# A change to a kernel

A Trainium2 kernel in raw Bass for eight cores. Each change is traced through the code before it is run; then its result is given, and at the end why.

## The inputs

The reference program's inputs, by name, type and shape, before any split over the cores:

~~~text
x: float32 [32, 64, 256]
ctx_2048: float32 [32, 64, 256]
L0_xattn_gamma: float32 [64]
L0_xattn_beta: float32 [64]
L0_xattn_Wq: float32 [512, 64]
L0_xattn_bq: float32 [512]
L0_xattn_Wkv: float32 [1024, 64]
L0_xattn_bkv: float32 [1024]
L0_xattn_Wo: float32 [64, 512]
L0_xattn_bo: float32 [64]
L1_xattn_ln1_w: float32 [256]
L1_xattn_ln1_b: float32 [256]
L1_xattn_ln2_w: float32 [256]
L1_xattn_ln2_b: float32 [256]
L1_xattn_maa_x: float32 [256]
L1_xattn_maa_w: float32 [256]
L1_xattn_maa_k: float32 [256]
L1_xattn_maa_v: float32 [256]
L1_xattn_maa_r: float32 [256]
L1_xattn_maa_g: float32 [256]
L1_xattn_maa_w1: float32 [256, 160]
L1_xattn_maa_w2: float32 [5, 32, 256]
L1_xattn_time_decay: float32 [256]
L1_xattn_decay_w1: float32 [256, 64]
L1_xattn_decay_w2: float32 [64, 256]
L1_xattn_faaaa: float32 [32, 8, 1]
L1_xattn_Wr: float32 [256, 256]
L1_xattn_Wk: float32 [256, 256]
L1_xattn_Wv: float32 [256, 256]
L1_xattn_Wg: float32 [256, 256]
L1_xattn_Wo: float32 [256, 256]
L1_xattn_gn_w: float32 [256]
L1_xattn_gn_b: float32 [256]
L1_xattn_fmaa_k: float32 [256]
L1_xattn_fmaa_r: float32 [256]
L1_xattn_fWk: float32 [256, 256]
L1_xattn_fWr: float32 [256, 256]
L1_xattn_fWv: float32 [256, 256]
~~~

## The kernel

This version passes the check below. Parts that the changes do not touch are left out, as marked.

~~~python
import numpy as np
import concourse.bass as bass
from concourse import mybir
from concourse.alu_op_type import AluOpType as ALU
from contextlib import ExitStack
from typing import Callable, NamedTuple
FP32 = mybir.dt.float32
FR = mybir.dt.float32r
BF16 = mybir.dt.bfloat16
ACT = mybir.ActivationFunctionType
CORES = 8
B_ALL, L, C = 32, 64, 256
B = B_ALL // CORES
P = 128
PAIRS = B // 2
# ... lines 16 to 20 left out
T = B * L
TT = T // P
CT = C // P
HS = 8
MAA = 5
# ... lines 26 to 33 left out
FIELDS = [*[(n, CT) for n in VECTORS],
          ("maa_w1", CT * MAA * MD), ("maa_w2", 4 * C), ("maa_w2g", C), ("decay_w1", CT * DD), ("decay_w2", C),
          *[(n, CT * C) for n in SQUARES],
          ("ones8", P), ("mean8", P), ("centre8", P), ("spread", HS * P), ("gather", HS * P)]
def offsets(fields):
    at, out = 0, {}
    for name, width in fields:
        out[name] = (at, width)
        at += width
    return out, at
OFF, WIDTH = offsets(FIELDS)
OFF0, WIDTH0 = offsets(FIELDS0)
PARTS0 = [0, OFF0["wq"][0], OFF0["wv"][0], WIDTH0]
def build(nc, dram):
    with ExitStack() as es:
        def sb(name, shape, dtype=FP32):
            return es.enter_context(nc.sbuf_tensor(name, shape, dtype))
        def sem(name):
            return es.enter_context(nc.semaphore(name))
        shared = Shared(nc, es, sb, sem)
# ... lines 54 to 82 left out
class Shared:
    def __init__(self, nc, es, sb, sem):
        self.banks = [es.enter_context(nc.psum_tensor(f"bank{b}", [P, 512], FP32)) for b in range(8)]
# ... lines 86 to 94 left out
        self.spread = sb("spread_fr", [P, HS, P], FR)
        self.gn_half = sb("gn_half", [P, 2, CT])
        self.wd = sb("wd", [P, CT, B, L])
        self.a = sb("a", [P, CT * HS, B, L])
        self.xx = sb("xx", [P, CT, T])
# ... lines 100 to 102 left out
    def par(self, name, *dims):
        at, width = OFF[name]
        v = self.params[:, at:at + width]
        return v.rearrange("p (a b) -> p a b", a=dims[0]) if dims else v
    def keep_clock(self, nc, bank, n):
        for _ in range(n):
            nc.tensor.matmul(bank[:, :], self.idle[:, 0:P], self.idle[:, :], start=True, stop=True)
class Norm:
    def __init__(self, sb, sem, name):
# ... lines 112 to 115 left out
        self.xa = sb("xa_" + name, [P, CT, B, L + 1])
        self.sx = sb("sx_" + name, [P, CT, T])
# ... lines 118 to 130 left out
    def inverse_std(self, nc, act, eps, j):
# ... lines 132 to 135 left out
        nc.scalar.activation(self.rstd[:, j:j + 1], self.rstd[:, j:j + 1], ACT.Exp, scale=-0.5)\
            .then_inc(self.rstd_done, 1)
    def normalise(self, nc, dve, X, j):
        dve.wait_ge(self.rstd_done, j + 1)
        nc.vector.tensor_scalar(self.xh[:, j, :], X[:, j, :], self.mom[:, j, 0:1], self.rstd[:, j:j + 1],
                                ALU.subtract, ALU.mult).then_inc(self.normalised, 1)
    def turn(self, nc, pe, banks, ident, tokens):
        for j in tokens:
            pe.wait_ge(self.normalised, j + 1)
            for c in range(CT):
                ins = nc.tensor.transpose(banks[c][:, j * P:(j + 1) * P], self.xh[:, j, c * P:(c + 1) * P],
# ... lines 147 to 149 left out
    def tokens_before(self, c, tokens):
        return by_sample(self.sx[:, c, :])[:, tokens, :], self.xa[:, c, tokens, 0:L], self.xa[:, c, tokens, 1:L + 1]
    def affine(self, nc, act, banks, weight, bias, samples, done=0):
        for c in range(CT):
            act.wait_ge(self.turned, done + c + 1)
            nc.scalar.activation(self.xa[:, c, samples, 1:L + 1], by_sample(banks[c][:, 0:T])[:, samples, :],
                                 ACT.Identity, scale=weight[:, c:c + 1], bias=bias[:, c:c + 1])\
# ... lines 157 to 160 left out
        difference, before, token = self.tokens_before(c, samples)
        nc.vector.tensor_tensor(difference, before, token, ALU.subtract).then_inc(self.diff_done, 1)
def by_sample(t):
    return t.rearrange("p (b l) -> p b l", l=L)
PAIR_SAMPLES = [slice(0, 2), slice(2, 4)]
def low_inputs(nc, dve, shared, pair):
# ... lines 167 to 170 left out
    for c in range(CT):
        dve.wait_ge(N1.diff_done, done + c + 1)
        difference, _, token = N1.tokens_before(c, samples)
        nc.vector.scalar_tensor_tensor(by_sample(shared.xx[:, c, :])[:, samples, :], difference,
                                       shared.par("maa_x")[:, c:c + 1], token, ALU.mult, ALU.add)\
            .then_inc(shared.low_input, 1)
def low_products(nc, pe, shared, pair, low_banks):
    maa_w1 = shared.par("maa_w1", CT)
    for ci in range(CT):
        pe.wait_ge(shared.low_input, CT * pair + ci + 1)
        for bank, cols in zip(low_banks, (slice(0, P), slice(P, P + MD))):
            ins = nc.tensor.matmul(bank, maa_w1[:, ci, cols], shared.xx[:, ci, pair * P:(pair + 1) * P],
# ... lines 183 to 185 left out
def attention(nc, sb, sem, shared, dram):
    banks, X, ident, norm1 = shared.banks, shared.X, shared.ident, shared.norm1
    p0 = sb("params0_sb", [P, WIDTH0])
    def par0(name, *dims):
        at, width = OFF0[name]
        t = p0[:, at:at + width]
# ... lines 192 to 196 left out
    HALF_PAIRS = [(h, copy) for h in range(2) for copy in range(2)]
# ... lines 198 to 200 left out
    spread = sb("spread_sq", [P, PAIRS])
# ... lines 202 to 218 left out
    score_banks = banks[0:3]
    turned = banks[3:5]
    acc = [banks[5][:, s * C:(s + 1) * C] for s in range(2)]
    misc = [banks[6], banks[7]]
    block_mean, block_var = misc[0][:, 0:PAIRS], misc[0][:, PAIRS:2 * PAIRS]
    qk_fold = [b[:, 0:HP * CC].rearrange("p (v c) -> p v c", v=HP) for b in banks[0:2]]
    bias_fold = banks[2][:, 0:2 * HP].rearrange("p (v h) -> p v h", h=2)
    z_fold = [b[:, 0:HP * CC].rearrange("p (v c) -> p v c", v=HP) for b in banks[3:5]]
    def scores(g, h):
        return score_banks[(2 * g + h) % 3]
    def by_head(bank):
        return bank[:, :].rearrange("p (h c) -> p h c", h=H)
    def shape3(bank):
        return bank[:, :].rearrange("p (a n) -> p a n", a=2)
# ... lines 233 to 276 left out
    MISC = [("qq", 0), ("qq", 1), ("qq", 2), ("z", 0), ("qq", 3), ("z", 1),
# ... lines 278 to 291 left out
    def gpsimd(pool):
        pool.wait_ge(loaded0[2], 16)
        nc.gpsimd.tensor_copy(ident[:, :], par0("ident")).then_inc(ident_copied, 1)
        def normalise(g, h):
            s = g % 2
            pool.wait_ge(recip_ready, 2 * g + h + 1)
            for q in range(QT):
                n = 2 * h + q
                row = probs[:, s, h, q, :]
                nc.gpsimd.tensor_scalar(row, row, recip[:, s, n:n + 1], 1.0, ALU.mult, ALU.mult)\
                    .then_inc(norm_ready, 1)
        for g in range(UNITS):
            for h in range(2):
                normalise(g, h)
            if g == UNITS // 2 + 1:
# ... lines 307 to 313 left out
                nc.gpsimd.memset(shared.wd[:, :, :, 0:1], 0.0).then_inc(shared.constants_ready, 1)
                pool.wait_ge(loaded_params, 16)
                at = OFF["gn_w"][0]
                nc.gpsimd.tensor_scalar(shared.gn_half.rearrange("p a c -> p (a c)"),
                                        shared.params[:, at:at + 2 * CT], 0.5, 0.0, ALU.mult, ALU.add)\
                    .then_inc(shared.constants_ready, 1)
            if g > UNITS // 2 and g % 2:
                per_unit = HS // (UNITS // 4)
                first = (g - UNITS // 2) // 2 * per_unit
                for t in range(first, first + per_unit):
                    nc.gpsimd.tensor_copy(shared.spread[:, t, :], shared.par("spread", HS)[:, t, :])\
                        .then_inc(shared.constants_ready, 1)
    def vector(dve):
# ... lines 327 to 339 left out
        nc.vector.tensor_tensor(spread[:, :], offset[:, :], offset[:, :], ALU.mult).then_inc(gn_offsets, 1)
        dve.wait_ge(gn_offsets, 2)
        nc.vector.tensor_tensor(spread[:, :], spread[:, :], var, ALU.add).then_inc(gn_offsets, 1)
        dve.wait_ge(qk_folded, 1)
        nc.vector.tensor_scalar(wqk[:, :, 1, :], qk_fold[1], SCALE, None, ALU.mult).then_inc(wqk_by_dve, 1)
        dve.wait_ge(gn_rstd, 1)
        nc.vector.tensor_scalar(gn_scale[:, :], rstd[:, :], par0("gamma"), None, ALU.mult).then_inc(gn_affine, 1)
        dve.wait_ge(gn_affine, 1)
        nc.vector.tensor_tensor(shift_neg[:, :], gn_scale[:, :], block_mean, ALU.mult).then_inc(gn_affine, 1)
        dve.wait_ge(gn_affine, 2)
        nc.vector.tensor_scalar(gn_shift[:, :], shift_neg[:, :], -1.0, par0("beta"), ALU.mult, ALU.add)\
            .then_inc(gn_affine, 1)
        dve.wait_ge(gn_affine, 3)
        for p in range(PAIRS):
            nc.vector.tensor_scalar(xn[:, p, :], X[:, p, :], gn_scale[:, p:p + 1], gn_shift[:, p:p + 1],
                                    ALU.mult, ALU.add).then_inc(xn_ready, 1)
        dve.wait_ge(bias_folded, 1)
        for h in range(2):
            nc.vector.tensor_scalar(qq_bias[HALF[h], :], bias_fold[HALF[h], :, h], SCALE, None, ALU.mult)\
# ... lines 359 to 404 left out
        for g in range(UNITS):
# ... lines 406 to 422 left out
            if g == 0:
                dve.wait_ge(out_bias_folded, 1)
                nc.vector.tensor_tensor(out_bias[:, :], par0("bo"), banks[5][:, 0:1], ALU.add)\
# ... lines 426 to 437 left out
    def scalar(act):
# ... lines 439 to 446 left out
        nc.scalar.activation(rstd[:, :], rstd[:, :], ACT.Exp, scale=-0.5).then_inc(gn_rstd, 1)
        act.wait_ge(qk_folded, 1)
        nc.scalar.activation(wqk[:, :, 0, :], qk_fold[0], ACT.Copy, scale=SCALE).then_inc(wqk_by_act, 1)
# ... lines 450 to 460 left out
        def take(kind, n):
# ... lines 462 to 466 left out
            else:
                act.wait_ge(z_full, n + 1)
                nc.scalar.copy(z[:, n, 0, :, :], by_head(misc[0])).then_inc(z_by_act, 1)
        def take_pT(g):
# ... lines 471 to 473 left out
            nc.scalar.copy(pT[:, g % 2, 0, :, :], shape3(turned[0])).then_inc(pT_by_act, 1)
# ... lines 475 to 480 left out
        nc.scalar.copy(wz[:, :, 0, :], z_fold[0]).then_inc(wz_by_act, 1)
# ... lines 482 to 501 left out
    def tensor(pe):
# ... lines 503 to 509 left out
        for v in range(HP):
            for h, copy in HALF_PAIRS:
                ins = nc.tensor.matmul(qk_fold[h][HALF[copy], v, :], wq[HALF[h], v, :], wk[HALF[h], v, :],
# ... lines 513 to 515 left out
        nc.tensor.matmul(block_var, block, spread[:, :], start=True, stop=True).then_inc(gn_vars, 1)
# ... lines 517 to 521 left out
        def product(kind, n):
            at = MISC.index((kind, n))
            if at > 0:
                kind_was, n_was = MISC[at - 1]
# ... lines 526 to 572 left out
                    ins = nc.tensor.transpose(turned[h][:, k * C + q * P:k * C + q * P + P],
                                              probs[:, g % 2, h, q, k * P:(k + 1) * P], ident[:, :])
            ins.then_inc(turned_ready, 1)
        def attend(g):
            m, v = divmod(g, HP)
            if g == 0:
                pe.wait_ge(out_bias_ready, 1)
            if v == 0:
                pe.wait_ge(z_by_act, m + 1)
                pe.wait_ge(z_by_dve, m + 1)
                if m > 0:
                    pe.wait_ge(residual_added, m)
            pe.wait_ge(pT_by_act, g + 1)
            pe.wait_ge(pT_by_dve, g + 1)
            for k in range(QT):
                for h in range(2):
                    ins = nc.tensor.matmul(acc[m % 2][HALF[h]], z[:, m, k, 2 * v + h, :], pT[:, g % 2, h, k, :],
                                           start=v == 0 and k == 0, stop=v == HP - 1 and k == QT - 1,
                                           skip_group_check=True)
            ins.then_inc(attended, 1)
        product("qq", 0)
        product("qq", 1)
        score(0)
        product("qq", 2)
        pe.wait_ge(loaded0[2], 16)
        for v in range(HP):
            for h, copy in HALF_PAIRS:
                ins = nc.tensor.matmul(z_fold[h][HALF[copy], v, :], wv[HALF[h], v, :], wo[HALF[h], v, :],
                                       start=True, stop=True)
        ins.then_inc(z_folded, 1)
        for v in range(HP):
            for rows in HALF:
                ins = nc.tensor.matmul(banks[5][rows, 0:1], wo[:, v, :], bv[:, v:v + 1],
                                       start=v == 0, stop=v == HP - 1, skip_group_check=True)
        ins.then_inc(out_bias_folded, 1)
        score(1)
        product("z", 0)
        pe.wait_ge(ident_copied, 1)
        for g in range(UNITS):
            m, v = divmod(g, HP)
            if g + 2 < UNITS:
                score(g + 2)
            if g in IN_SLOT:
                product(*IN_SLOT[g])
            turn(g, 0)
            turn(g, 1)
            if g == 0:
                product("qq", 3)
            if g > 0:
                attend(g - 1)
            if m == B - 1 and v == 0:
                pe.wait_ge(z_by_act, B)
                pe.wait_ge(z_by_dve, B)
                norm1.turn(nc, pe, misc, ident, [0])
        attend(UNITS - 1)
        low_products(nc, pe, shared, 0, low_banks_of(shared, 0))
        shared.keep_clock(nc, banks[0], 7)
    return Layer(sync, gpsimd, vector, scalar, tensor)
def low_banks_of(shared, pair):
    one, two = ((6, 7), (4, 5))[pair]
    return shared.banks[one][:, 0:P], shared.banks[two][0:MD, 0:P]
def rwkv(nc, sb, sem, shared, dram):
    par, banks, X, ident = shared.par, shared.banks, shared.X, shared.ident
    N1, N2, wd, a = shared.norm1, shared.norm2, shared.wd, shared.a
    ones8, mean8, centre8 = par("ones8"), par("mean8"), par("centre8")
    gather = par("gather", HS)
    maa_w1, maa_w2, maa_w2g = par("maa_w1", CT), par("maa_w2", 4), par("maa_w2g")
    decay_w1, decay_w2 = par("decay_w1", CT), par("decay_w2")
    W = {n: par(n, CT) for n in SQUARES}
    vec = {n: par(n) for n in VECTORS}
    low1 = sb("low1", [P, T])
    low2 = sb("low2", [MD, T])
    xj = [sb(f"xj{j}", [P, CT, T]) for j in range(MAA)]
    dh = sb("dh", [DD, T])
    we = sb("we", [P, CT, T])
    r, k, v1, g, uk, own, yd, sq, rstd = (
        sb(n, [P, CT, T]) for n in ("r", "k", "v1", "g", "uk", "own", "yd", "sq", "group_rstd"))
    vhi, vlo = (sb(n, [P, CT, T], FR) for n in ("vhi", "vlo"))
    RING = 6
    LAG = 3
# ... lines 653 to 665 stand in the diff
             "key_relu", "key_squared", "receptance_product", "receptance_tanh", "value_product", "value_gated",
             "output_ready", "stored"]
    S = {n: sem("l1_" + n) for n in names}
    decay_low = banks[6][0:DD, 0:T]
    bank = [bank[:, 0:T] for bank in banks]
    turn1 = y = [bank[0], bank[1]]
    turn2 = [[bank[0], bank[1]], [bank[7], bank[6]]]
    mix_banks = [[bank[2], bank[3]], [bank[0], bank[1]], [bank[2], bank[3]], [bank[0], bank[1]], [bank[0], bank[1]]]
    MIX_BEFORE = {2: 0, 3: 1, 4: 3}
    HALVES = [slice(0, P), slice(P, T)]
# ... lines 676 to 684 stand in the diff
    MIX = ("w", "k", "v", "r", "g")
    SRC = {"w": 0, "k": 1, "v": 2, "r": 3, "g": 4}
    MIXED_BY_POOL = ("k", "r")
# ... lines 688 to 693 stand in the diff
        by_dve = n in RS_BY_DVE
        engine.wait_ge(S["rs_by_dve" if by_dve else "rs_by_pool"], count(n, by_dve))
    def wait_mixed(engine, name):
        by_pool = name in MIXED_BY_POOL
        own = [m for m in MIX if (m in MIXED_BY_POOL) == by_pool]
        engine.wait_ge(S["mixed_by_pool" if by_pool else "mixed_by_dve"], own.index(name) + 1)
    def tiles_by_sample(t):
        return t.rearrange("p c (b l) -> p c b l", b=B)
    def sync(sp):
        for b in range(TT):
            sp.wait_ge(S["output_ready"], sum(1 for piece in VALUES if piece[0] <= b))
            sp.dma_start(dram["out_dram"][b], X[:, b, :]).then_inc(S["stored"], 16)
        sp.wait_ge(S["stored"], 16 * TT)
    def gpsimd(pool):
        for name in MIXED_BY_POOL:
# ... lines 709 to 715 stand in the diff
            if n == 0 or t == 0:
                pool.wait_ge(S["r_taken"], c + 1)
            if n >= RING:
                pool.wait_ge(S["rs_summed"], n - RING + 1)
            nc.gpsimd.tensor_tensor(rs[:, n % RING, :], r[:, c, :], s[:, n % RING, :], ALU.mult)\
                .then_inc(S["rs_by_pool"], 1)
    def vector(dve):
        def mixed(dst, N, weight, c, done, samples):
            nc.vector.scalar_tensor_tensor(by_sample(dst[:, c, :])[:, samples, :],
                                           by_sample(N.sx[:, c, :])[:, samples, :],
                                           vec[weight][:, c:c + 1], N.xa[:, c, samples, 1:L + 1],
                                           ALU.mult, ALU.add).then_inc(done, 1)
        dve.wait_ge(shared.constants_ready, 3 + HS)
        for c in range(CT):
            dve.wait_ge(N1.turned, CT + c + 1)
            nc.vector.tensor_scalar(N1.xa[:, c, PAIR_SAMPLES[1], 1:L + 1], by_sample(turn1[c][:, P:T]),
                                    vec["ln1_w"][:, c:c + 1], vec["ln1_b"][:, c:c + 1], ALU.mult, ALU.add)\
                .then_inc(N1.affine_done, 1)
        low_inputs(nc, dve, shared, 1)
        def add_token(name):
            dve.wait_ge(S["mix_difference"], mix_count(MIX.index(name)))
            x = tiles_by_sample(xj[SRC[name]][:, :, :])
            nc.vector.tensor_tensor(x, x, N1.xa[:, :, :, 1:L + 1], ALU.add).then_inc(S["mixed_by_dve"], 1)
        def mix_difference(i, c, half=None):
            name = MIX[i]
            tokens = slice(0, T) if half is None else HALVES[half]
            dve.wait_ge(S["mix_product"], mix_count(i, c, 0 if half == 0 else 1))
            nc.vector.scalar_tensor_tensor(xj[SRC[name]][:, c, tokens], mix_banks[i][c][:, tokens],
                                           vec["maa_" + name][:, c:c + 1], N1.sx[:, c, tokens],
                                           ALU.add, ALU.mult).then_inc(S["mix_difference"], 1)
        def mix_in(i, half=None):
            for c in range(CT):
                mix_difference(i, c, half)
            if MIX[i] not in MIXED_BY_POOL and half != 0:
                add_token(MIX[i])
        for i in range(2):
            mix_in(i, 0)
        for i in range(2):
            mix_in(i, 1)
        for i in range(2, MAA - 1):
            mix_in(i)
        def v_low(c):
            dve.wait_ge(S["v_high"], c + 1)
            nc.vector.tensor_tensor(vlo[:, c, :], v_bank[c], vhi[:, c, :].bitcast(FP32), ALU.subtract)\
                .then_inc(S["v_low"], 1)
        def ruk(c):
            dve.wait_ge(S["r_taken"], c + 1)
            nc.vector.scalar_tensor_tensor(uk[:, c, :], k[:, c, :], vec["faaaa"][:, c:c + 1], r[:, c, :],
                                           ALU.mult, ALU.mult).then_inc(S["ruk_ready"], 1)
        def own_part(c):
            dve.wait_ge(S["ruk_summed"], c + 1)
            dve.wait_ge(S["v_taken"], c + 1)
            nc.vector.tensor_tensor(own[:, c, :], ruk_bank[c], v1[:, c, :], ALU.mult).then_inc(S["own_ready"], 1)
        def gate(c):
# ... lines 770 to 775 stand in the diff
            if n >= RING:
                dve.wait_ge(S["rs_summed"], n - RING + 1)
            nc.vector.tensor_tensor(rs[:, n % RING, :], r[:, c, :], s[:, n % RING, :], ALU.mult)\
                .then_inc(S["rs_by_dve"], 1)
        def step(n):
# ... lines 781 to 795 stand in the diff
            if part == 0:
                dve.wait_ge(S["group_rstd"], c + 1)
                nc.vector.scalar_tensor_tensor(yd[:, c, :], y[c], shared.gn_half[:, 0, c:c + 1],
                                               rstd[:, c, :], ALU.mult, ALU.mult).then_inc(S["scaled"], 1)
            if part == 1:
                dve.wait_ge(S["scaled"], c + 1)
                dve.wait_ge(S["gate_ready"], c + 1)
# ... lines 803 to 811 stand in the diff
                products_with_r(n)
            for between in BETWEEN.get(n, ()):
                between()
        for c in range(CT):
            gate(c)
        for c in range(CT):
            for part in range(2):
                group_norm(c, part)
        def residual(b):
            dve.wait_ge(S["output_product"], b + 1)
            nc.vector.tensor_tensor(X[:, b, :], output_bank[b], X[:, b, :], ALU.add)\
                .then_inc(S["residual_added"], 1)
        residual(0)
        dve.wait_ge(S["residual_added"], 1)
        N2.moments(nc, dve, X, 0)
        residual(1)
        N2.normalise(nc, dve, X, 0)
        dve.wait_ge(S["residual_added"], 2)
        N2.moments(nc, dve, X, 1)
        dve.wait_ge(N2.turned, 2)
        nc.vector.tensor_scalar(N2.xa[:, 1, PAIR_SAMPLES[0], 1:L + 1], by_sample(turn2[0][1][:, 0:P]),
                                vec["ln2_w"][:, 1:2], vec["ln2_b"][:, 1:2], ALU.mult, ALU.add)\
            .then_inc(S["affine_by_dve"], 1)
        def difference(b):
            dve.wait_ge(N2.affine_done, 1 if b == 0 else 1 + CT)
            if b == 0:
                dve.wait_ge(S["affine_by_dve"], 1)
                dve.wait_ge(N2.state_in, 1)
            samples = PAIR_SAMPLES[b]
            nc.vector.tensor_tensor(tiles_by_sample(N2.sx[:, :, :])[:, :, samples, :],
                                    N2.xa[:, :, samples, 0:L], N2.xa[:, :, samples, 1:L + 1],
                                    ALU.subtract).then_inc(N2.diff_done, 1)
        def mixes_of(b):
            dve.wait_ge(N2.diff_done, b + 1)
            for dst, weight, done in ((fk, "fmaa_k", S["key_input"]), (fr, "fmaa_r", S["receptance_input"])):
                for c in range(CT):
                    mixed(dst, N2, weight, c, done, PAIR_SAMPLES[b])
        difference(0)
        N2.normalise(nc, dve, X, 1)
        mixes_of(0)
        difference(1)
        mixes_of(1)
        for b in range(TT):
            dve.wait_ge(S["key_relu"], b + 1)
            nc.vector.tensor_tensor(kk[:, b, :], kk[:, b, :], kk[:, b, :], ALU.mult).then_inc(S["key_squared"], 1)
        def gate_value(n):
            b, cols, bank_cols = VALUES[n]
            dve.wait_ge(S["value_product"], n + 1)
            dve.wait_ge(S["receptance_tanh"], b + 1)
            nc.vector.scalar_tensor_tensor(rr[:, b, cols], rr[:, b, cols], 1.0, bank_cols, ALU.add, ALU.mult)\
                .then_inc(S["value_gated"], 1)
        def add_value(n):
            b, cols, _ = VALUES[n]
            dve.wait_ge(S["value_gated"], n + 1)
            nc.vector.scalar_tensor_tensor(X[:, b, cols], rr[:, b, cols], 0.5, X[:, b, cols], ALU.mult, ALU.add)\
                .then_inc(S["output_ready"], 1)
        gate_value(0)
        add_value(0)
        for part in (gate_value, add_value):
            for n in range(1, len(VALUES)):
                part(n)
    def scalar(act):
        act.preload_act_table(ACT.Tanh)
        for pair in range(PAIRS):
            for n, (low, bank) in enumerate(zip((low1, low2), low_banks_of(shared, pair))):
                act.wait_ge(shared.low_product, 2 * pair + n + 1)
                nc.scalar.activation(low[:, pair * P:(pair + 1) * P], bank, ACT.Tanh).then_inc(S["low_tanh"], 1)
        act.wait_ge(S["decay_low"], 1)
        nc.scalar.activation(dh[:, :], decay_low, ACT.Tanh).then_inc(S["decay_tanh"], 1)
        def take(name, c):
            to, bank = {"k": (k, k_bank), "r": (r, r_bank), "v": (v1, v_bank)}[name]
            act.wait_ge(S[name + "_product"], c + 1)
            if name == "v":
                act.wait_ge(S["v_low"], c + 1)
            nc.scalar.copy(to[:, c, :], bank[c]).then_inc(S[name + "_taken"], 1)
        def take_high_v(c):
            act.wait_ge(S["v_product"], c + 1)
            nc.scalar.copy(vhi[:, c, :], v_bank[c]).then_inc(S["v_high"], 1)
        def decay(c):
            act.wait_ge(S["decay_product"], c + 1)
            nc.scalar.activation(we[:, c, :], decay_bank[c], ACT.Exp, bias=vec["time_decay"][:, c:c + 1])\
                .then_inc(S["decay_rate"], 1)
# ... lines 894 to 912 stand in the diff
            if c == 0:
                act.preload_act_table_set("natural_log_exp_and_others")
            act.wait_ge(S["group_var"], c + 1)
            nc.scalar.activation(rstd[:, c, :], var_bank[c], ACT.Ln, bias=shared.eps[:, 0:1])\
                .then_inc(S["group_log"], 1)
            act.wait_ge(S["group_log"], c + 1)
            nc.scalar.activation(rstd[:, c, :], rstd[:, c, :], ACT.Exp, scale=-0.5).then_inc(S["group_rstd"], 1)
        def affine(b, c):
            act.wait_ge(N2.turned, CT * b + c + 1)
            nc.scalar.activation(N2.xa[:, c, PAIR_SAMPLES[b], 1:L + 1],
                                 by_sample(turn2[b][c][:, b * P:(b + 1) * P]), ACT.Identity,
                                 scale=vec["ln2_w"][:, c:c + 1], bias=vec["ln2_b"][:, c:c + 1])\
                .then_inc(N2.affine_done, 1)
        N2.inverse_std(nc, act, shared.eps, 0)
        affine(0, 0)
        N2.inverse_std(nc, act, shared.eps, 1)
        for c in range(CT):
            affine(1, c)
        act.preload_act_table(ACT.Tanh)
        for b in range(TT):
            act.wait_ge(S["key_product"], b + 1)
            nc.scalar.activation(kk[:, b, :], key_bank[b], ACT.Relu).then_inc(S["key_relu"], 1)
        for b in range(TT):
            act.wait_ge(S["receptance_product"], b + 1)
            nc.scalar.activation(rr[:, b, :], receptance_bank[b], ACT.Tanh, scale=0.5)\
                .then_inc(S["receptance_tanh"], 1)
    def tensor(pe):
        def product(bank, w, src, cols):
            for ci in range(CT):
                ins = nc.tensor.matmul(bank, w[:, ci, cols], src[:, ci, :], start=ci == 0, stop=ci == CT - 1)
            return ins
        def tile(c):
            return slice(c * P, (c + 1) * P)
        N1.turn(nc, pe, turn1, ident, [1])
        def mix(i, half=None):
            j = SRC[MIX[i]]
            tokens = slice(0, T) if half is None else HALVES[half]
            w, src = (maa_w2g[0:MD], low2) if j == 4 else (maa_w2[:, j], low1)
            pe.wait_ge(S["low_tanh"], 1 if half == 0 else 4 if j == 4 else 3)
            for c in range(CT):
                if half == 1:
                    pe.wait_ge(S["mix_difference"], mix_count(i, c, 0))
                if i in MIX_BEFORE:
                    pe.wait_ge(S["mix_difference"], mix_count(MIX_BEFORE[i], c))
                nc.tensor.matmul(mix_banks[i][c][:, tokens], w[:, tile(c)], src[:, tokens],
                                 start=True, stop=True).then_inc(S["mix_product"], 1)
        def project(name, c):
            if c == 0:
                wait_mixed(pe, name)
            if name in ("k", "v") and c == 0:
                pe.wait_ge(S["low_tanh"], 2 * PAIRS)
            if (name, c) == ("k", 1):
                pe.wait_ge(S["k_taken"], 1)
            if (name, c) == ("v", 1):
                pe.wait_ge(S["decay_rate"], 1)
            if (name, c) == ("r", 1):
                pe.wait_ge(S["k_taken"], 2)
            to = {"k": k_bank, "v": v_bank, "r": r_bank}[name][c]
            product(to, W["W" + name], xj[SRC[name]], tile(c)).then_inc(S[name + "_product"], 1)
        def project_decay(c):
            if c == 0:
                pe.wait_ge(S["decay_tanh"], 1)
            else:
                pe.wait_ge(S["r_taken"], 1)
            nc.tensor.matmul(decay_bank[c], decay_w2[0:DD, tile(c)], dh[:, :], start=True, stop=True)\
                .then_inc(S["decay_product"], 1)
# ... lines 979 to 1005 stand in the diff
            wait_rs(pe, n)
            if n == 0:
                pe.wait_ge(S["mix_difference"], mix_count(MAA - 1))
            nc.tensor.matmul(y[c], gather[:, t, :], rs[:, n % RING, :], start=t == 0, stop=t == HS - 1)\
                .then_inc(S["rs_summed"], 1)
        def add_own(c):
            pe.wait_ge(S["own_ready"], c + 1)
            nc.tensor.matmul(y[c], centre8, own[:, c, :], start=False, stop=False)
# ... lines 1014 to 1022 stand in the diff
        pe.wait_ge(N1.affine_done, 2 * CT)
        mix(1, 0)
        mix(0, 1)
        mix(1, 1)
        mix(2)
        wait_mixed(pe, "w")
        for ci in range(CT):
            ins = nc.tensor.matmul(decay_low, decay_w1[:, ci, :], xj[SRC["w"]][:, ci, :],
                                   start=ci == 0, stop=ci == CT - 1)
        ins.then_inc(S["decay_low"], 1)
        mix(3)
        project("v", 0)
        project("k", 0)
        project_decay(0)
        for n in range(VRING):
            spread_v(n)
# ... lines 1039 to 1046 stand in the diff
            for between in BETWEEN.get(n, ()):
                between()
            if n >= LAG:
                sum_rs(n - LAG)
        variance(0)
        add_own(1)
        for n in range(NS - LAG, NS):
            sum_rs(n)
        variance(1)
        def token_product(bank, src, w, done, ready):
            for ci in range(CT):
                pe.wait_ge(ready, ci + 1)
                for b in range(TT):
                    ins = nc.tensor.matmul(bank[b], src[:, ci, b * P:(b + 1) * P], w[:, ci, :],
                                           start=ci == 0, stop=ci == CT - 1)
                    if ci == CT - 1:
                        ins.then_inc(done, 1)
        shared.keep_clock(nc, banks[2], 4)
        token_product(output_bank, yd, W["Wo"], S["output_product"], S["gated"])
        shared.keep_clock(nc, banks[4], 5)
        N2.turn(nc, pe, turn2[0], ident, [0])
        shared.keep_clock(nc, banks[4], 2)
        N2.turn(nc, pe, turn2[1], ident, [1])
        def key(b):
            for c in range(CT):
                for ci in range(CT):
                    if c == 0:
                        pe.wait_ge(S["key_input"], CT * b + ci + 1)
                    ins = nc.tensor.matmul(key_bank[b][:, tile(c)], W["fWk"][:, ci, tile(c)],
                                           fk[:, ci, b * P:(b + 1) * P], start=ci == 0, stop=ci == CT - 1)
            ins.then_inc(S["key_product"], 1)
        def receptance(b):
            pe.wait_ge(S["receptance_input"], CT * (b + 1))
            for ci in range(CT):
                ins = nc.tensor.matmul(receptance_bank[b], fr[:, ci, b * P:(b + 1) * P], W["fWr"][:, ci, :],
                                       start=ci == 0, stop=ci == CT - 1)
            ins.then_inc(S["receptance_product"], 1)
        def value(b, cols, bank_cols):
            pe.wait_ge(S["key_squared"], b + 1)
            for ci in range(CT):
                ins = nc.tensor.matmul(bank_cols, kk[:, b, tile(ci)], W["fWv"][:, ci, cols],
                                       start=ci == 0, stop=ci == CT - 1)
            ins.then_inc(S["value_product"], 1)
        for b in range(TT):
            key(b)
            receptance(b)
        for piece in VALUES:
            value(*piece)
    return Layer(sync, gpsimd, vector, scalar, tensor)
def constants():
    p = np.arange(P)
    head = p[:, None] // HS == p[None, :] // HS
    spread = np.stack([(head & (p[:, None] % HS == t)) for t in range(HS)], 1).astype(np.float32)
    gather = np.stack([(head & (p[None, :] % HS == t)) for t in range(HS)], 1).astype(np.float32)
    gather = gather - head[:, None, :] / np.float32(HS)
    head = head.astype(np.float32)
    return {"ones8": head,
            "mean8": head / np.float32(HS), "centre8": np.eye(P, dtype=np.float32) - head / np.float32(HS),
            "spread": spread.reshape(P, -1), "gather": gather.reshape(P, -1)}
def constants0():
    p = np.arange(P)
    block = (p[:, None] // CC == p[None, :] // CC).astype(np.float32) / np.float32(CC)
    return {"block": block, "ident": np.eye(P, dtype=np.float32)}
def tiles(a):
    return a.reshape(-1, P, a.shape[1]).transpose(1, 0, 2).reshape(P, -1)
def pack0(inputs):
    def l0(name):
        return np.asarray(inputs["L0_xattn_" + name])
    def twice(a):
        return np.concatenate([a, a], 0)
    def by_head(w):
        pairs = w.reshape(HP, 2, CC, -1)
        full = np.zeros((HP, 2, CC, 2, w.shape[1]), w.dtype)
        for h in range(2):
            full[:, h, :, h] = pairs[:, h]
        return tiles(full.reshape(HP * P, -1))
    f = {"wq": tiles(l0("Wq")), "wk": tiles(l0("Wkv")[:HP * P]), "wv": tiles(l0("Wkv")[HP * P:]),
         "bq": by_head(l0("bq")[:, None]), "wo": tiles(np.ascontiguousarray(l0("Wo").T)),
         "bv": l0("bkv")[HP * P:].reshape(HP, P).T,
         "gamma": twice(l0("gamma")[:, None]), "beta": twice(l0("beta")[:, None]), "bo": twice(l0("bo")[:, None]),
         **constants0()}
    return np.ascontiguousarray(np.concatenate([f[name] for name, _ in FIELDS0], 1))
def pack(inputs):
# ... lines 1130 to 1142 left out
    for name in VECTORS:
        f[name] = l1(name).reshape(CT, P).T
    for name in SQUARES:
        f[name] = tiles(l1(name).T)
    return np.ascontiguousarray(np.concatenate([f[name] for name, _ in FIELDS], 1))
def kernel(**inputs):
# ... lines 1149 to 1166 left out
    return np.concatenate([np.asarray(r["out_dram"]).reshape(B, L, C) for r in result.results], 0)
~~~

## The check

Each version is built for the chip and then run in the instruction-level simulator with its race detector on. The run must end, and the outputs must be finite and agree with the reference within bounds. A version can fail by a data race, a semaphore race, a deadlock, NaN or inf, wrong values, a read of memory that it has not written, or a refusal by the build. The simulator fills memory that was never written with NaN and refuses most reads of bytes that still belong to an earlier tile.

## Change 1, to the kernel above

~~~diff
--- before.py
+++ after.py
@@ -653,13 +653,14 @@
     VRING = 2
     s = sb("s", [P, RING, T])
     rs = sb("rs", [P, RING, T])
+    spread_copy = sb("spread_copy", [P, 2, T])
     fk, fr = (sb(n, [P, CT, T]) for n in ("fk", "fr"))
     kk = sb("kk", [P, TT, CT * P])
     rr = sb("rr", [P, TT, C])
     names = ["low_tanh", "mix_product", "mix_difference", "mixed_by_dve", "mixed_by_pool",
              "decay_low", "decay_tanh", "decay_product", "decay_rate", "decay_ready", "k_product", "k_taken",
              "v_product", "v_taken", "v_high", "v_low", "r_product", "r_taken", "ruk_ready", "ruk_summed",
-             "own_ready", "gate_product", "gate_tanh", "gate_ready", "v_spread", "kv_ready", "state_ready",
+             "own_ready", "gate_product", "gate_tanh", "gate_ready", "v_spread", "kv_by_dve", "kv_by_pool", "spread_copied", "decay_placed", "state_ready",
              "rs_by_pool", "rs_by_dve", "rs_summed", "squared", "group_var", "group_log", "group_rstd",
              "scaled", "gated", "output_product", "residual_added", "affine_by_dve",
              "key_input", "receptance_input", "key_product",
@@ -676,9 +677,10 @@
     def mix_count(i, c=CT - 1, half=1):
         return CT * i + c + 1 + (2 * CT if half else 0)
     k_bank, v_bank, decay_bank, r_bank = [bank[7], bank[7]], [bank[4], bank[5]], [bank[5], bank[6]], [bank[6], bank[7]]
-    ruk_bank, gate_bank = [bank[4], bank[4]], [bank[5], bank[6]]
+    ruk_bank, gate_bank = [bank[5], bank[5]], [bank[6], bank[7]]
+    decay_in_psum = [by_sample(banks[4][:, c * T:(c + 1) * T]) for c in range(CT)]
     v_banks = [bank[2], bank[3]]
-    var_bank = [bank[7], bank[4]]
+    var_bank = [banks[5][:, 0:T], banks[5][:, T:2 * T]]
     output_bank = [bank[2], bank[3]]
     key_bank, receptance_bank = [bank[4], bank[5]], [bank[0], bank[1]]
     VALUES = [(0, slice(0, C), bank[2]), (1, slice(0, P), bank[3][:, 0:P]), (1, slice(P, C), bank[4][:, 0:P])]
@@ -688,6 +690,17 @@
     STEPS = [(c, t) for c in range(CT) for t in range(HS)]
     NS = len(STEPS)
     RS_BY_DVE = (NS - 1,)
+    KV_BY_POOL = (3, 6, 9, 12)
+    SPREADS = [0, 1, 3, 2, 4, 6, 5, 7, 9, 8, 10, 12, 11, 13, 14, 15]
+    def spread_bank(n):
+        return v_banks[SPREADS.index(n) % VRING]
+    def kv_before(n):
+        return sum(1 for m in range(n + 1) if m not in KV_BY_POOL)
+    def wait_spread_taken(engine, n):
+        if n in KV_BY_POOL:
+            engine.wait_ge(S["spread_copied"], KV_BY_POOL.index(n) + 1)
+        else:
+            engine.wait_ge(S["kv_by_dve"], kv_before(n))
     def count(step, group):
         return sum(1 for n in range(step + 1) if (n in RS_BY_DVE) == group)
     def wait_rs(engine, n):
@@ -709,7 +722,16 @@
             pool.wait_ge(S["mix_difference"], mix_count(MIX.index(name)))
             x = tiles_by_sample(xj[SRC[name]][:, :, :])
             nc.gpsimd.tensor_tensor(x, x, N1.xa[:, :, :, 1:L + 1], ALU.add).then_inc(S["mixed_by_pool"], 1)
+        def products_with_k(n):
+            c = STEPS[n][0]
+            at = KV_BY_POOL.index(n)
+            pool.wait_ge(S["spread_copied"], at + 1)
+            pool.wait_ge(S["k_taken"], c + 1)
+            nc.gpsimd.tensor_tensor(a[:, n, :, 1:L], by_sample(spread_copy[:, at % 2, :])[:, :, 0:L - 1],
+                                    by_sample(k[:, c, :])[:, :, 0:L - 1], ALU.mult).then_inc(S["kv_by_pool"], 1)
         for n, (c, t) in enumerate(STEPS):
+            if n + 2 in KV_BY_POOL:
+                products_with_k(n + 2)
             if n in RS_BY_DVE:
                 continue
             pool.wait_ge(S["state_ready"], n + 1)
@@ -770,6 +792,10 @@
             dve.wait_ge(S["gate_tanh"], c + 1)
             nc.vector.scalar_tensor_tensor(g[:, c, :], g[:, c, :], 1.0, gate_bank[c], ALU.add, ALU.mult)\
                 .then_inc(S["gate_ready"], 1)
+        def place_decay(c):
+            dve.wait_ge(S["decay_ready"], c + 1)
+            dve.wait_ge(S["v_taken"], 1)
+            nc.vector.tensor_copy(decay_in_psum[c], wd[:, c, :, :]).then_inc(S["decay_placed"], 1)
         def products_with_r(n):
             c = STEPS[n][0]
             dve.wait_ge(S["state_ready"], n + 1)
@@ -781,15 +807,21 @@
             c, t = STEPS[n]
             if t == 0:
                 dve.wait_ge(S["k_taken"], c + 1)
-            dve.wait_ge(S["v_spread"], n + 1)
-            nc.vector.tensor_tensor(a[:, n, :, 1:L], by_sample(v_banks[n % VRING])[:, :, 0:L - 1],
-                                    by_sample(k[:, c, :])[:, :, 0:L - 1], ALU.mult).then_inc(S["kv_ready"], 1)
-            dve.wait_ge(S["kv_ready"], n + 1)
-            if t == 0:
-                dve.wait_ge(S["decay_ready"], c + 1)
+            if n in KV_BY_POOL:
+                dve.wait_ge(S["kv_by_pool"], KV_BY_POOL.index(n) + 1)
+            else:
+                dve.wait_ge(S["v_spread"], SPREADS.index(n) + 1)
+                nc.vector.tensor_tensor(a[:, n, :, 1:L], by_sample(spread_bank(n))[:, :, 0:L - 1],
+                                        by_sample(k[:, c, :])[:, :, 0:L - 1], ALU.mult).then_inc(S["kv_by_dve"], 1)
+                dve.wait_ge(S["kv_by_dve"], kv_before(n))
+            if n == 0:
+                dve.wait_ge(S["decay_ready"], 1)
+            else:
+                dve.wait_ge(S["decay_placed"], c + 1)
             if n >= RING:
                 wait_rs(dve, n - RING)
-            nc.vector.tensor_tensor_scan(s[:, n % RING, :], wd[:, c, :, :].rearrange("p b l -> p (b l)"),
+            factors = wd[:, c, :, :] if n == 0 else decay_in_psum[c]
+            nc.vector.tensor_tensor_scan(s[:, n % RING, :], factors.rearrange("p b l -> p (b l)"),
                                          a[:, n, :, :].rearrange("p b l -> p (b l)"), 0.0,
                                          ALU.mult, ALU.add).then_inc(S["state_ready"], 1)
         def group_norm(c, part):
@@ -803,9 +835,9 @@
                 nc.vector.scalar_tensor_tensor(yd[:, c, :], yd[:, c, :], shared.gn_half[:, 1, c:c + 1],
                                                g[:, c, :], ALU.add, ALU.mult).then_inc(S["gated"], 1)
         v_low(0)
-        BETWEEN = {1: [lambda: mix_difference(MAA - 1, 0)], 2: [lambda: mix_difference(MAA - 1, 1)],
+        BETWEEN = {0: [lambda: place_decay(0)], 1: [lambda: mix_difference(MAA - 1, 0)], 2: [lambda: mix_difference(MAA - 1, 1)],
                    3: [lambda: ruk(0)], 4: [lambda: v_low(1)], 5: [lambda: add_token("g")],
-                   6: [lambda: own_part(0)], 7: [lambda: ruk(1)], 13: [lambda: own_part(1)]}
+                   6: [lambda: place_decay(1)], 7: [lambda: ruk(1)], 8: [lambda: own_part(0)], 13: [lambda: own_part(1)]}
         for n in range(NS):
             step(n)
             if n in RS_BY_DVE:
@@ -894,19 +926,31 @@
             act.wait_ge(S["decay_rate"], c + 1)
             nc.scalar.activation(wd[:, c, :, 1:L], by_sample(we[:, c, :])[:, :, 0:L - 1], ACT.Exp, scale=-1.0)\
                 .then_inc(S["decay_ready"], 1)
+        def copy_spread(n):
+            at = KV_BY_POOL.index(n)
+            act.wait_ge(S["v_spread"], SPREADS.index(n) + 1)
+            if at >= 2:
+                act.wait_ge(S["kv_by_pool"], at - 1)
+            nc.scalar.copy(spread_copy[:, at % 2, :], spread_bank(n)).then_inc(S["spread_copied"], 1)
+        def gate_tanh(c):
+            act.wait_ge(S["gate_product"], c + 1)
+            nc.scalar.activation(g[:, c, :], gate_bank[c], ACT.Tanh, scale=0.5).then_inc(S["gate_tanh"], 1)
         take_high_v(0)
         take("k", 0)
         decay(0)
         take("v", 0)
         take("r", 0)
+        copy_spread(3)
         take("k", 1)
         take_high_v(1)
+        copy_spread(6)
         decay(1)
         take("r", 1)
         take("v", 1)
-        for c in range(CT):
-            act.wait_ge(S["gate_product"], c + 1)
-            nc.scalar.activation(g[:, c, :], gate_bank[c], ACT.Tanh, scale=0.5).then_inc(S["gate_tanh"], 1)
+        copy_spread(9)
+        gate_tanh(0)
+        copy_spread(12)
+        gate_tanh(1)
         for c in range(CT):
             act.wait_ge(S["rs_summed"], (c + 1) * HS)
             nc.scalar.activation(sq[:, c, :], y[c], ACT.Square).then_inc(S["squared"], 1)
@@ -979,27 +1023,27 @@
         def sum_ruk(c):
             pe.wait_ge(S["ruk_ready"], c + 1)
             if c == 0:
-                pe.wait_ge(S["v_taken"], 1)
+                pe.wait_ge(S["v_taken"], 2)
             else:
                 pe.wait_ge(S["own_ready"], 1)
             nc.tensor.matmul(ruk_bank[c], ones8, uk[:, c, :], start=True, stop=True).then_inc(S["ruk_summed"], 1)
         def project_gate(c):
             if c == 0:
                 wait_mixed(pe, "g")
-                pe.wait_ge(S["v_taken"], 2)
+                pe.wait_ge(S["decay_rate"], 2)
             else:
-                pe.wait_ge(S["decay_rate"], 2)
+                pe.wait_ge(S["r_taken"], 2)
             product(gate_bank[c], W["Wg"], xj[SRC["g"]], tile(c)).then_inc(S["gate_product"], 1)
-        def spread_v(n):
+        def spread_v(at):
+            n = SPREADS[at]
             c, t = STEPS[n]
-            if n == 0:
+            if at == 0:
                 pe.wait_ge(S["mix_difference"], mix_count(2))
-            if n >= VRING:
-                pe.wait_ge(S["kv_ready"], n - VRING + 1)
-            if t == 0:
-                pe.wait_ge(S["v_low"], c + 1)
-            nc.tensor.matmul(v_banks[n % VRING], shared.spread[:, t, :], vhi[:, c, :], start=True, stop=False)
-            nc.tensor.matmul(v_banks[n % VRING], shared.spread[:, t, :], vlo[:, c, :], start=False, stop=True)\
+            if at >= VRING:
+                wait_spread_taken(pe, SPREADS[at - VRING])
+            pe.wait_ge(S["v_low"], c + 1)
+            nc.tensor.matmul(spread_bank(n), shared.spread[:, t, :], vhi[:, c, :], start=True, stop=False)
+            nc.tensor.matmul(spread_bank(n), shared.spread[:, t, :], vlo[:, c, :], start=False, stop=True)\
                 .then_inc(S["v_spread"], 1)
         def sum_rs(n):
             c, t = STEPS[n]
@@ -1014,9 +1058,9 @@
         def variance(c):
             pe.wait_ge(S["squared"], c + 1)
             if c == 0:
-                pe.wait_ge(S["r_taken"], 2)
+                pe.wait_ge(S["own_ready"], 2)
             else:
-                pe.wait_ge(S["own_ready"], 2)
+                pe.wait_ge(S["group_log"], 1)
             nc.tensor.matmul(var_bank[c], mean8, sq[:, c, :], start=True, stop=True).then_inc(S["group_var"], 1)
         mix(0, 0)
         low_products(nc, pe, shared, 1, low_banks_of(shared, 1))
@@ -1039,8 +1083,8 @@
         project("r", 0)
         mix(4)
         BETWEEN = {0: [lambda: project("k", 1)], 2: [lambda: project("v", 1)], 3: [lambda: project_decay(1)],
-                   4: [lambda: project("r", 1)], 5: [lambda: sum_ruk(0)], 9: [lambda: sum_ruk(1)],
-                   7: [lambda: project_gate(0)], 10: [lambda: add_own(0)], 11: [lambda: project_gate(1)]}
+                   4: [lambda: project("r", 1)], 6: [lambda: sum_ruk(0)],
+                   7: [lambda: project_gate(0)], 10: [lambda: sum_ruk(1), lambda: add_own(0)], 11: [lambda: project_gate(1)]}
         for n in range(NS):
             if n + VRING < NS:
                 spread_v(n + VRING)
~~~

### Trace

1. Hunks in order:
- Adds SBUF `spread_copy` [128, 2, 256] fp32 (2 KiB per partition). Semaphore `kv_ready` becomes `kv_by_dve`, `kv_by_pool`, `spread_copied`, `decay_placed`.
- `ruk_bank` becomes 5,5; `gate_bank` 6,7; `decay_in_psum` is the two halves of bank 4; `var_bank` is the two halves of bank 5.
- Adds `KV_BY_POOL`, `SPREADS`, and the helpers for bank, count and wait.
- Pool: `products_with_k` for steps 3, 6, 9, 12, into `a`.
- DVE: `place_decay`; `step` split by producer; the scan reads PSUM factors except at n=0; BETWEEN gets 0, 6, 8.
- ACT: four `copy_spread`, with `gate_tanh` interleaved.
- PE: waits of `sum_ruk`, `project_gate`, `spread_v`, `variance`; BETWEEN order.

2. Operands. `spread_copy` is written by ACT from PSUM and read by Pool from SBUF, so Pool touches no PSUM. `tensor_copy(decay_in_psum[c], wd[:, c, :, :])` is [128,4,64] fp32 both sides; fp32 is the legal write width. The scan takes factors from PSUM and `a` from SBUF: one PSUM tensor input, the most the Trainium skill's PSUM page allows on VectorE. Halves of bank 4 are 1 KiB each, inside 2 KiB. The 2 KiB SBUF growth is small, and no total can be formed from the printed lines.

3. Do the spread positions and banks match? `SPREADS` is a permutation of 0..15. Position p uses bank 2 + p%2, and `spread_v(at)` waits for `SPREADS[at - VRING]`, the previous tenant of that bank.
- at=2 (step 3, bank 2): step 0 taken, `kv_by_dve` 1.
- at=3 (step 2, bank 3): step 1, value 2.
- at=4 (step 4): step 3, `spread_copied` 1.
- at=5 (step 6): step 2, kv_before(2)=3.
- at=7 (step 7): step 6, `spread_copied` 2.
- at=10 (step 10): step 9, `spread_copied` 3.
- at=13 (step 13): step 12, `spread_copied` 4.
- at=15 (step 15): step 13, kv_before(13)=10, which is 14 steps less four.

Each counter has one incrementing engine, in step order, so each value names one read. Readers wait `SPREADS.index(n) + 1`: step 2 needs 4, step 5 needs 7, step 8 needs 10. ACT and DVE never read one bank together, because each fill has one reader. Closed.

4. `spread_copy` reuse: slot at%2. Copy 9 (at=2) waits `kv_by_pool` 1, the product of step 3, the last reader of slot 0. Copy 12 (at=3) waits 2. Pool waits `spread_copied` at+1 and `k_taken` c+1 (1,1,2,2). The scan of such a step waits `kv_by_pool` at+1. Closed.

5. Is vhi/vlo of tile 1 ready when position 8 (step 9) precedes step 8? The old `t == 0` test would have missed it; the new code waits `v_low` c+1 on every spread. `v_low(1)` itself waits `v_high` 2. Closed by `pe.wait_ge(S["v_low"], c + 1)`.

6. Bank 4. Tenants: low product of pair 1, `v_bank[0]`, then decay factors. `project("v", 0)` waits `low_tanh` 4. `place_decay` waits `v_taken` 1, and that take follows `v_low` 1 and, on ACT, the high copy. After that only DVE touches bank 4 in the loop, since ruk and variance left it. Scans n=1..7 wait `decay_placed` 1, scans 8..15 wait 2, so the same-engine read after write is held by a semaphore. Column l=0 of `wd` comes from the memset behind `constants_ready`, waited at the start of the DVE part. `keep_clock(banks[4], 5)` follows `gated`, which DVE raises after its scans.

7. Bank 5. `decay_bank[0]` is read by `decay_rate` 1; `project("v", 1)` waits that. `sum_ruk(0)` now waits `v_taken` 2, after both the ACT and DVE reads of `v_bank[1]`. `sum_ruk(1)` waits `own_ready` 1. `variance(0)` waits `own_ready` 2, the last ruk read. `variance(1)` writes the other half of the same bank while ACT might still read var 0: `group_log` 1 is raised by the Ln that reads it, and PE waits for that. Clearing bits on start does not harm finished data. Closed.

8. Banks 6 and 7. Bank 6: decay_low (`decay_tanh` 1 is waited before r0), r0 (`r_taken` 1 before decay 1), decay 1 (`decay_rate` 2 before gate 0). Bank 7: k0, k1 (`k_taken` 1), r1 (`k_taken` 2), gate 1 (`r_taken` 2). The DVE `gate` reads follow `gate_tanh`; they precede `gated`, hence also `N2.turn` into banks 7 and 6.

9. Deadlock, early part. ACT: copy 3 needs v_spread 3, PE trip 0, which needs DVE step 0; step 0 needs `decay_ready` 1 and k0, both earlier on ACT. `place_decay(0)` needs `v_taken` 1, ready from ACT. Pool computes product 3 on its trip 1, before waiting state 2. DVE step 3 then proceeds. v_low(1) after step 4 needs `v_product` 2 (PE trip 2) and copies k1, high v1, free on ACT after copy 3.
DVE step 5 needs v_spread 7: PE trip 4, waiting kv 4, step 4. Copy 6 needs v_spread 6, PE trip 3. `place_decay(1)` after step 6 needs `decay_product` 2, PE trip 3, and ACT is free past copy 6.

10. Deadlock, middle. PE trip 6 waits `ruk_ready` 1 and `v_taken` 2: ACT reaches v1 after r1 (PE trip 4) and `v_low` 2 (DVE after step 4). PE trip 7 waits kv 6, step 7, then gate 0 needs token g after step 5. DVE step 8 needs v_spread 10 from trip 7; `own_part(0)` after it has `ruk_summed` 1 from trip 6. Step 9 needs Pool product 9, on trip 7, fed by copy 9 (v_spread 9, trip 6). Ring waits there: Pool rs 7 needs `rs_summed` 2, PE trip 4.

11. Deadlock, late. Copy 12 sits after `gate_tanh(0)`, whose product is PE trip 7, and needs v_spread 12 from trip 9, which needs kv 7, step 8. Product 12 is on Pool trip 10; DVE step 12 follows. PE trip 10 `sum_ruk(1)` needs `ruk_ready` 2 (after step 7) and `own_ready` 1 (after step 8). `own_part(1)` after step 13 has its sum from trip 10. Trip 11 needs `spread_copied` 4, available. Step 15 on DVE needs `rs_summed` 10, PE trip 12. At the tail ACT does Square 0, waits `group_var` 1; PE gives it on `squared` 1 and `own_ready` 2; `group_log` 1 precedes ACT's wait on `rs_summed` 16, so `variance(1)` is free. No cycle.

12. Accumulation. `add_own(0)` runs on trip 10 before `sum_rs(7)` with stop; `add_own(1)` runs before sums 13 to 15. The group in y[c] opens at sum 0 or sum 8 (trip 11). Copies of fp32 spreads and decays keep their values, so results match.

13. Weighing. No fault is found. The riskiest new access is the pair of variance halves in bank 5, closed by `pe.wait_ge(S["group_log"], 1)`, next to the PSUM decay factors, closed by the `decay_placed` and `v_taken` waits. The remaining doubt is SBUF room and the semaphore total, whose sums are not printed. The forecast is that the version passes.

Verdict before the run: it passes the check (chance of passing: 88 in 100).

### Result

The version passed the check. It also gave the right result on a Trainium2 chip.

## Why change 1 passed

A near version deadlocked:

~~~text
DeadlockException: Deadlock detected!
simulate(): machine quiescent with 37 timeline(s) still parked — deadlock:
  core 0 I-1014: parked on SemWait { wait: SyncWait { sync_type: semaphore, id: 202, ant_name: Some("l1_group_var"), wait_mode: sem_ge_imm, wait_value: Some(1), wait_reg: None }, receive_overhead_ns: 8 }
  core 0 I-1769: parked on SemWait { wait: SyncWait { sync_type: semaphore, id: 188, ant_name: Some("l1_own_ready"), wait_mode: sem_ge_imm, wait_value: Some(2), wait_reg: None }, receive_overhead_ns: 29 }
[cut]
~~~

From that version to this one:

~~~diff
--- before.py
+++ after.py
@@ -1084,6 +1084,6 @@
         mix(4)
         BETWEEN = {0: [lambda: project("k", 1)], 2: [lambda: project("v", 1)], 3: [lambda: project_decay(1)],
-                   4: [lambda: project("r", 1)], 6: [lambda: sum_ruk(0)], 10: [lambda: sum_ruk(1)],
-                   7: [lambda: project_gate(0)], 10: [lambda: add_own(0)], 11: [lambda: project_gate(1)]}
+                   4: [lambda: project("r", 1)], 6: [lambda: sum_ruk(0)],
+                   7: [lambda: project_gate(0)], 10: [lambda: sum_ruk(1), lambda: add_own(0)], 11: [lambda: project_gate(1)]}
         for n in range(NS):
             if n + VRING < NS:
~~~

The riskiest spot is the relocated `sum_ruk(1)`. The chain is: `own_part(1)` on DVE waits `ruk_summed` 2, it raises `own_ready` to 2, and `variance(0)` on PE now waits for that value. In this version `10: [lambda: sum_ruk(1), lambda: add_own(0)]` issues both calls on trip 10. `sum_ruk(1)` needs `ruk_ready` 2 (after DVE step 7) and `own_ready` 1 (after step 8), neither of which depends on trip 10, so the chain closes.

The near version had key 10 twice. A Python dict literal keeps the last value, so `sum_ruk(1)` was never issued and `ruk_summed` stopped at 1. DVE therefore parks in `own_part(1)` after step 13. PE still finishes the trips, because `spread_v(15)` needs no DVE step past 13 and `sum_rs(12)` needs only step 12, and then stops in `variance(0)`: the message's I-1769, `l1_own_ready` value 2. ACT has squared tile 0 and waits `l1_group_var` value 1, I-1014. DVE's own wait is in the cut part, so it is likely rather than shown. The deciding rule is Python's duplicate key rule applied to the code; the message's two waits agree with it.

This version ran correctly in the simulator and, separately, on a chip.

The trace in hindsight. Steps 10 and 11 decided it: they place `sum_ruk(1)` on trip 10, with `ruk_ready` 2 and `own_ready` 1 already reachable, and follow it to `own_part(1)` and `variance(0)`. The counts recheck: `kv_before(13)` is 10, step 8 needs `v_spread` 10, and copy 12 needs `v_spread` 12 from trip 9. The trace never says that the two BETWEEN dicts hold no repeated key, though its trip listing reads the pair at key 10 correctly. The result settles the doubt about SBUF room and the semaphore total, whose sums rest on left-out lines.

To carry over. When a change moves calls between trips in a dict literal such as `BETWEEN`, check that each key stands once and that every semaphore value waited for still has an issued producer, here `ruk_summed` 2 behind `own_ready` 2.
